# A change to a kernel

A Trainium2 kernel in Tile. Each change is traced through the code before it is run; then its result is given, and at the end why.

## The kernel

This version passes the check below. Parts that the changes do not touch are left out, as marked.

~~~python
import math
from contextlib import ExitStack, nullcontext
import concourse.bass as bass
import concourse.tile as tile
from concourse import mybir
from concourse.bass import ds
from concourse.masks import make_identity
from concourse._compat import with_exitstack
F32 = mybir.dt.float32
I32 = mybir.dt.int32
I16 = mybir.dt.int16
BF16 = mybir.dt.bfloat16
AF = mybir.ActivationFunctionType
ALU = mybir.AluOpType
AX = mybir.AxisListType
PSUM = bass.MemoryType.PSUM
DRAM = bass.MemoryType.DRAM
PE = mybir.EngineType.PE
DVE = mybir.EngineType.DVE
P = 128
N, E, D, M = 12500, 200000, 32, 8
NB = -(-N // P)
NP = NB * P
TAIL = N - (NB - 1) * P
U, GT = 4, 4
C = U * GT
NTICK = -(-E // (C * P))
NT = NTICK * C
NG = NTICK * GT
EP = NT * P
# ... lines 31 to 37 stand in the diff
F0 = 113
S3, S6, S10 = 1 / math.sqrt(3), 1 / math.sqrt(6), 1 / math.sqrt(10)
PW_S, PW_V = 0.17677669529663687, 0.25
INV_SQRT3, TANH_GAIN = 0.5773502691896258, 1.593
class Graph:
    def __init__(self, ctx, tc, a):
        nc = self.nc = tc.nc
        self.tc, self.a = tc, a
        const = ctx.enter_context(tc.tile_pool(name="const", bufs=1))
        self.ident = const.tile([P, P], F32, name="ident")
        make_identity(nc, self.ident)
        self.identb = const.tile([P, P], BF16, name="identb")
        nc.vector.tensor_copy(self.identb, self.ident)
        self.iota = const.tile([P, W * P], F32, name="iota")
        nc.gpsimd.iota(self.iota, pattern=[[1, W * P]], base=0, channel_multiplier=0,
                       allow_small_or_imprecise_dtypes=True)
        self.iotab = const.tile([P, W * P], BF16, name="iotab")
        nc.vector.tensor_copy(self.iotab, self.iota)
        self.pw = const.tile([P, W], F32, name="pw")
        nc.gpsimd.iota(self.pw, pattern=[[P, W]], base=0, channel_multiplier=1,
                       allow_small_or_imprecise_dtypes=True)
        self.dstf = const.tile([P, NG, U], F32, name="dstf")
        self.b0 = const.tile([P, NG], F32, name="b0")
        self.bcur = const.tile([P, NG], F32, name="bcur")
        self.bi = const.tile([1, NG], I32, name="bi")
        self.rel = const.tile([P, NG, U], F32, name="rel")
        self.relf = self.rel.rearrange("p g u -> p (g u)")
        rounds = const.tile([P, 1], I32, name="rounds")
        with tc.tile_pool(name="pre", bufs=1) as pre, \
                tc.tile_pool(name="preps", bufs=2, space=PSUM) as pps:
            dsti = pre.tile([P, NT], I32, name="dsti")
            nc.sync.dma_start(dsti, a["dst_col"])
            nc.vector.tensor_copy(self.dstf.rearrange("p g u -> p (g u)"), dsti)
            blk = pre.tile([P, NG, U], I32, name="blk")
            nc.vector.tensor_single_scalar(blk.rearrange("p g u -> p (g u)"), dsti, 7,
                                           op=ALU.arith_shift_right)
            mn = pre.tile([P, 2, NG], F32, name="mn")
            nc.vector.tensor_reduce(mn[:, 0, :], blk, AX.X, ALU.min)
            nc.vector.tensor_reduce(mn[:, 1, :], blk, AX.X, ALU.max)
            K = NG // 4
            mm = pre.tile([K, 8], F32, name="mm")
            for k in range(2):
                for c in range(4):
                    t = pps.tile([K, P], F32, name="t")
                    nc.tensor.transpose(t, mn[:, k, c * K:(c + 1) * K], self.ident)
                    nc.vector.tensor_reduce(mm[:, k * 4 + c:k * 4 + c + 1], t, AX.X,
                                            ALU.min if k == 0 else ALU.max)
            nc.vector.tensor_sub(mm[:, 4:8], mm[:, 4:8], mm[:, 0:4])
            span = pre.tile([P, NG], F32, name="span")
            for k, o in ((0, self.b0), (1, span)):
                bc = pps.tile([P, NG], F32, name="bc")
                for c in range(4):
                    nc.tensor.matmul(bc[:, c * K:(c + 1) * K],
                                     mm[:, k * 4 + c:k * 4 + c + 1].to_broadcast([K, P]),
                                     self.ident[:K, :K], start=True, stop=True)
                nc.vector.tensor_copy(o, bc)
            widest = pre.tile([P, 1], F32, name="widest")
            nc.vector.tensor_reduce(widest, span, AX.X, ALU.max)
            nc.vector.tensor_copy(rounds, widest)
            nc.vector.tensor_single_scalar(rounds, rounds, 1, op=ALU.arith_shift_right)
# ... lines 98 to 101 left out
    def over_edges(self, name, gathers, tiles, body, engines=(DVE,), before=None, dt=F32, unroll=2,
# ... lines 103 to 105 left out
        width, tdt = gathers[0].shape[1], gathers[0].dtype
        nc.vector.tensor_copy(self.bcur, self.b0)
        with tc.tile_pool(name=f"{name}_pipe", bufs=1) as pool, \
                tc.tile_pool(name=f"{name}_oh", bufs=ohbufs) as ohp, tc.For_i(0, self.rounds, 1):
            self.begin(self.bcur, before)
            nc.vector.tensor_scalar(self.bcur, self.bcur, float(W), float(NB), op0=ALU.add,
                                    op1=ALU.min)
            def load(pipe, s):
                idx = pipe.intermediate_tile([P, ng, C], I32, name="idx")
                nc.sync.dma_start(idx, a["ends"][ds(s, 1), :, 0:ng, :].rearrange("o p n c -> p (o n) c"))
                return idx
            def gather(pipe, s, idx):
                g = pipe.intermediate_tile([P, C, ng, width], tdt, name="g")
                for c in range(C):
                    for k, table in enumerate(gathers):
                        nc.gpsimd.indirect_dma_start(
                            out=g[:, c, k, :], out_offset=None, in_=table[:, :],
                            in_offset=bass.IndirectOffsetOnAxis(ap=idx[:, k, c:c + 1], axis=0))
                got = [g]
                for k, (shape, source) in enumerate(tiles):
                    t = pipe.intermediate_tile(shape, source(0).dtype, name=f"in{k}")
                    nc.sync.dma_start(t, source(s))
                    got.append(t)
# ... lines 129 to 137 left out
            tc.For_i_pipelined([load, gather, compute], 0, NTICK, 1, pool=pool, unroll=unroll,
                               staged_num_bufs=bufs)
    def begin(self, b, before=None):
        nc = self.nc
        nc.vector.tensor_copy(self.bi, b[0:1, :])
        nc.vector.scalar_tensor_tensor(
            self.rel, b[:, :, None].to_broadcast([P, NG, U]), -float(P), self.dstf,
# ... lines 145 to 147 left out
    def straight_on(self, name, table, tiles, steps, order, before=None, between=None, bufs=2):
        nc, tc, a = self.nc, self.tc, self.a
        with tc.tile_pool(name=f"{name}_ix", bufs=1) as one, \
                tc.tile_pool(name=f"{name}_rows", bufs=2) as rows:
            src = one.tile([P, NT], I32, name="src")
            nc.sync.dma_start(src, a["src_col"])
            self.begin(self.b0, before)
            state = {}
            for t in range(NTICK + len(steps)):
                if between is not None:
                    between.clear()
                for k in order:
                    if 0 <= t - 1 - k < NTICK:
                        state[t - 1 - k] = steps[k](t - 1 - k, *state[t - 1 - k])
                if t >= NTICK:
                    continue
                g = rows.tile([P, C, table.shape[1]], table.dtype, name="g", bufs=bufs)
                for c in range(C):
                    with tc.issue_after(between[c]) if between else nullcontext():
                        nc.gpsimd.indirect_dma_start(
                            out=g[:, c, :], out_offset=None, in_=table[:, :],
                            in_offset=bass.IndirectOffsetOnAxis(ap=src[:, t * C + c:t * C + c + 1],
                                                                axis=0))
                got = [g]
                for k, (shape, source, n) in enumerate(tiles):
                    i = rows.tile(shape, source(0).dtype, name=f"in{k}", bufs=n)
                    nc.sync.dma_start(i, source(t))
                    got.append(i)
                state[t] = got
    def block(self, k, after=(), engines=(DVE,)):
        with ExitStack() as stack:
            for i in after:
                stack.enter_context(self.tc.issue_after(i.ins))
            return self.nc.values_load(self.bi[0:1, ds(k, 1)], engines=engines, min_val=0, max_val=NB)
    def onehot(self, pool, k, dt):
        oh = pool.tile([P, U, W * P], dt, name="oh")
        for u in range(U):
            self.nc.vector.tensor_scalar(oh[:, u, :], self.iota if dt is F32 else self.iotab,
                                         self.relf[:, ds(k * U + u, 1)], None, op0=ALU.is_equal)
        return oh
    def add_to_nodes(self, psum, acc, b, oh, feat, width):
        nc = self.nc
        ps = psum.tile([P, W, width], F32, name="ps")
        for h in range(W):
            for u in range(U):
                nc.tensor.matmul(ps[:, h, :], oh[:, u, h * P:(h + 1) * P], feat(u),
                                 start=(u == 0), stop=(u == U - 1))
        to = acc[:, ds(b, W), 0:width]
        return nc.vector.tensor_tensor(to, to, ps, op=ALU.add)
class Counts:
    def __init__(self, ctx, tc, a, gr, dram):
        self.nc, self.tc, self.a, self.gr = tc.nc, tc, a, gr
        self.matrix = dram.tile([NP, 1 << PITCH], BF16, name="matrix")
        self.keyrow = dram.tile([NTICK, C * P], F32, name="keyrow")
        const = ctx.enter_context(tc.tile_pool(name="counts", bufs=1))
        self.flag = const.tile([1, 1], F32, name="flag")
        self.flagi = const.tile([1, 2], I32, name="flagi")
    def order(self, row16):
        nc, tc, a = self.nc, self.tc, self.a
        with tc.tile_pool(name="row", bufs=1) as rp, \
                tc.tile_pool(name="rowps", bufs=1, space=PSUM) as rps:
            dst = rp.tile([NTICK, C, P], I32, name="dst")
            nc.scalar.dma_start(dst.rearrange("s c e -> s (c e)"), a["dst_row"])
            src = rp.tile([NTICK, C, P], I32, name="src")
            nc.scalar.dma_start(src.rearrange("s c e -> s (c e)"), a["src_row"])
            r16 = rp.tile([NTICK, C * P], I16, name="r16")
            nc.vector.tensor_copy(r16, dst.rearrange("s c e -> s (c e)"))
            nc.scalar.dma_start(row16[:, :], r16)
            mn = rp.tile([NTICK, C], F32, name="mn")
# ... lines 217 to 250 stand in the diff
            one = rp.tile([NTICK, 1], F32, name="one")
            nc.vector.memset(one, 1.0)
            ps = rps.tile([1, 1], F32, name="ps")
            nc.tensor.matmul(ps, sums, one, start=True, stop=True)
            nc.vector.tensor_tensor(self.flag, self.gr.rounds_tile, ps, op=ALU.add)
            nc.vector.tensor_scalar(self.flag, self.flag, 1.0, None, op0=ALU.is_equal)
            nc.vector.tensor_copy(self.flagi[:, 0:1], self.flag)
    def simple(self):
        return self.nc.values_load(self.flagi[0:1, 0:1], min_val=0, max_val=1)
    def clear(self, s, zero):
# ... lines 261 to 346 stand in the diff
def split3(nc, pool, name, y, shape, y3=None):
    *outer, n = shape
    if y3 is None:
        y3 = pool.tile([P, *outer, 3, n], BF16, name=f"{name}3")
    r = pool.tile([P, *outer, n], F32, name=f"{name}r")
    nc.scalar.copy(y3[:, :, 0, :], y)
    nc.vector.tensor_tensor(r, y, y3[:, :, 0, :], op=ALU.subtract)
    nc.scalar.copy(y3[:, :, 1, :], r)
    nc.vector.tensor_tensor(y3[:, :, 2, :], r, y3[:, :, 1, :], op=ALU.subtract)
    return y3
def layernorm(tc, x, add):
    nc = tc.nc
    with tc.tile_pool(name="ln", bufs=1) as pool:
        y = pool.tile([P, NB, D], F32, name="y")
        sq = pool.tile([P, NB, D], F32, name="sq")
        m = pool.tile([P, NB], F32, name="m")
        v = pool.tile([P, NB], F32, name="v")
        nc.vector.tensor_add(y, x, add)
        nc.vector.tensor_reduce(m, y, AX.X, ALU.add)
        nc.vector.tensor_scalar(m, m, -1.0 / D, None, op0=ALU.mult)
        nc.vector.tensor_tensor(y, y, m[:, :, None].to_broadcast([P, NB, D]), op=ALU.add)
        nc.scalar.activation(sq, y, AF.Square)
        nc.vector.tensor_reduce(v, sq, AX.X, ALU.add)
        nc.vector.tensor_scalar(v, v, 1.0 / D, EPS, op0=ALU.mult, op1=ALU.add)
        nc.scalar.activation(v, v, AF.Sqrt)
        nc.vector.reciprocal(v, v)
        nc.vector.tensor_tensor(x, y, v[:, :, None].to_broadcast([P, NB, D]), op=ALU.mult)
def store_table(nc, table, x):
    if len(x.shape) == 4:
        x = x.rearrange("p b k d -> p b (k d)")
    to = table.rearrange("(b p) d -> p b d", p=P)
    h = NB // 2
    nc.sync.dma_start(to[:, :h, :], x[:, :h, :])
    nc.scalar.dma_start(to[:, h:, :], x[:, h:, :])
@with_exitstack
def kernel_body(ctx: ExitStack, tc: tile.TileContext, a: dict, out: bass.AP):
    nc = tc.nc
    gr = Graph(ctx, tc, a)
    ident = gr.ident
    node = ctx.enter_context(tc.tile_pool(name="node", bufs=1))
    dram = ctx.enter_context(tc.tile_pool(name="tables", bufs=1, space=DRAM))
    tables = [dram.tile([NP, D], F32, name=f"table{k}") for k in range(2)]
    tables3 = [dram.tile([NP, 3 * D], BF16, name=f"table3_{k}") for k in range(5)]
    row16 = dram.tile([NTICK, C * P], I16, name="row16")
    normal = dram.tile([P, NT * 4], F32, name="normal")
    counts = Counts(ctx, tc, a, gr, dram)
    counts.order(row16)
    x = node.tile([P, NB, D], F32, name="x")
    nc.vector.memset(x[:, NB - 1, :], 0.0)
    half = NB // 2
    for lo, hi in ((0, half), (half, NB - 1)):
        nc.scalar.dma_start(x[:, lo:hi, :],
                            a["x"][lo * P:hi * P, :].rearrange("(b p) d -> p b d", p=P))
    nc.scalar.dma_start(x[:TAIL, NB - 1, :], a["x"][(NB - 1) * P:N, :])
    deg = node.tile([P, NB], F32, name="deg")
    dinv = node.tile([P, NB], F32, name="dinv")
    with tc.tile_pool(name="l0a", bufs=1) as outer:
        acc = outer.tile([P, NB, D + 1], F32, name="acc")
        with tc.tile_pool(name="l0", bufs=1) as one, tc.tile_pool(name="l0w", bufs=2) as work:
# ... lines 406 to 412 left out
            with tc.tile_pool(name="l0ps", bufs=4, space=PSUM) as psum:
                done = []
                zero = one.tile([P, DC], BF16, name="zero")
                nc.vector.memset(zero, 0.0)
                def body(s, gx, sh, block, onehot):
                    counts.clear(s, zero)
# ... lines 419 to 430 left out
                    def cols(t, lo, n):
                        return t[:, :, lo:lo + n][:, :, :, None].to_broadcast([P, C, n, M])
                    def view(lo):
                        return ft[:, :, lo:lo + 3 * M].rearrange("p c (k m) -> p c k m", m=M)
                    prod(ft[:, :, 0:D], gx, sh[:, :, 0:1].to_broadcast([P, C, D]))
                    prod(view(32), f0[:, :, None, :].to_broadcast([P, C, 3, M]), cols(s1, 0, 3))
                    t3 = work.tile([P, C, M, 3], F32, name="t3")
                    prod(t3.rearrange("p c m j -> p c j m"), fx[:, :, 0:3, :], cols(s1, 0, 3))
                    nc.vector.tensor_reduce(ft[:, :, 56:64], t3, AX.X, ALU.add)
# ... lines 440 to 443 left out
                    nc.vector.tensor_tensor(view(64), ta, tb, op=ALU.subtract)
                    a9 = work.tile([P, C, 9], F32, name="a9")
                    for lo, step, k in ((1, 2, 1), (2, 4, 0), (5, 2, 3)):
                        nc.scalar.copy(a9[:, :, lo:lo + step + 1:step],
                                       sh[:, :, 4 + k:5 + k].to_broadcast([P, C, 2]))
                    nc.scalar.mul(a9[:, :, 4:5], sh[:, :, 6:7], 2 * S3)
                    for at, op in ((0, ALU.subtract), (8, ALU.add)):
                        nc.vector.scalar_tensor_tensor(a9[:, :, at:at + 1], sh[:, :, 6:7], -S3,
                                                       sh[:, :, 8:9], op0=ALU.mult, op1=op)
                    tc_ = work.tile([P, C, 3, M], F32, name="tc")
                    for j in range(3):
                        o = (ta, tb, tc_)[j]
                        prod(o, fx[:, :, j:j + 1, :].to_broadcast([P, C, 3, M]), cols(a9, 3 * j, 3))
                    nc.vector.tensor_tensor(ta, ta, tb, op=ALU.add)
                    nc.vector.tensor_tensor(view(88), ta, tc_, op=ALU.add)
                    for q in range(GT):
                        b, oh = block(q), onehot(q)
                        ps = psum.tile([F0, W * P], F32, name="psT")
                        for u in range(U):
                            nc.tensor.matmul(ps, ft[:, q * U + u, :], oh[:, u, :], start=(u == 0),
                                             stop=(u == U - 1))
                        to = accT[:, ds(b * P, W * P)]
                        done.append(nc.vector.tensor_tensor(to, to, ps, op=ALU.add))
                def sh(s):
                    return a["sh"][ds(s, 1)].rearrange("o p c k -> p (o c) k")
                with tc.If(counts.simple() > 0) as way:
                    done.clear()
                    with tc.tile_pool(name="l0oh", bufs=3) as ohp:
                        gr.straight_on("l0", a["x"], [([P, C, 9], sh, 4)], [lambda s, g, t: body(
                            s, g, t, lambda q: gr.block(s * GT + q, done[-LA:][:1]),
                            lambda q: gr.onehot(ohp, s * GT + q, F32))], (0,), bufs=4)
                with way.Else():
                    gr.over_edges("l0", [a["x"]], [([P, C, 9], sh)],
                                  lambda s, g, rest, block, onehot: body(s, g[:, :, 0, :], rest[0],
                                                                         block, onehot))
            with tc.tile_pool(name="l0ps2", bufs=2, space=PSUM) as psum:
                per = 14
                for b in range(0, NB, per):
                    ps = psum.tile([P, per, D + 1], F32, name="pn")
                    for k in range(per):
                        nc.tensor.matmul(ps[:, k, :], accT[:, (b + k) * P:(b + k + 1) * P], wbig,
                                         start=True, stop=True)
                    nc.scalar.copy(acc[:, b:b + per, :], ps)
# ... lines 487 to 490 left out
    counts.build()
    stack = node.tile([3 * D, D], F32, name="stack")
    nc.vector.tensor_tensor(stack, ident[:3 * D, 0:D], ident[:3 * D, D:2 * D], op=ALU.add)
    nc.vector.tensor_tensor(stack, stack, ident[:3 * D, 2 * D:3 * D], op=ALU.add)
    def sums(name, table, y3, t):
        with tc.If(counts.good > 0) as way:
            with tc.tile_pool(name=f"{name}f", bufs=1) as one, \
                    tc.tile_pool(name=f"{name}g", bufs=4) as rows, \
                    tc.tile_pool(name=f"{name}m", bufs=4) as mats, \
                    tc.tile_pool(name=f"{name}o", bufs=3) as ohp, \
                    tc.tile_pool(name=f"{name}d", bufs=1, space=PSUM) as psd, \
                    tc.tile_pool(name=f"{name}p", bufs=2, space=PSUM) as psum:
                src = one.tile([P, (NTICK - ST) * C], I32, name="src")
                nc.sync.dma_start(src, a["src_col"][:, ST * C:])
                nc.vector.tensor_copy(gr.bi, gr.b0[0:1, :])
                nc.vector.scalar_tensor_tensor(
                    gr.rel, gr.b0[:, :, None].to_broadcast([P, NG, U]), -float(P), gr.dstf,
                    op0=ALU.mult, op1=ALU.add)
                acc = one.tile([P, NBW - BF, 3 * D], F32, name="acc")
# ... lines 510 to 513 left out
                units = [(h, b) for h in range(DC // CH) for b in range(NB)]
                banks = []
                def dense(h, b):
# ... lines 517 to 519 left out
                    (nc.sync, nc.scalar)[b % 2].dma_start(
                        m, counts.matrix[b * P:(b + 1) * P, h * CH:(h + 1) * CH])
# ... lines 522 to 529 left out
                    for k in range(0, CH // P, per):
                        pt = psum.tile([P, per, D], F32, name="pt", tag="ps")
# ... lines 532 to 536 left out
                for s in range(ST, NTICK):
                    g = rows.tile([P, C, 3 * D], BF16, name="g")
                    for c in range(C):
                        at = (s - ST) * C + c
                        nc.gpsimd.indirect_dma_start(
                            out=g[:, c, :], out_offset=None, in_=table[:, :],
                            in_offset=bass.IndirectOffsetOnAxis(ap=src[:, at:at + 1], axis=0))
                    until = len(units) * (s - ST + 1) // (NTICK - ST)
# ... lines 545 to 547 left out
                    for q in range(GT):
                        k = s * GT + q
                        with tc.issue_after(ends[-LA].ins) if len(ends) >= LA else nullcontext():
                            b = nc.values_load(gr.bi[0:1, k:k + 1], engines=(DVE,), min_val=BF,
                                               max_val=NB)
                        oh = ohp.tile([P, U, W * P], BF16, name="oh")
                        for u in range(U):
                            nc.vector.tensor_scalar(oh[:, u, :], gr.iotab, gr.rel[:, k, u:u + 1], None,
                                                    op0=ALU.is_equal)
                        ends.append(gr.add_to_nodes(psum, acc, b - BF, oh,
# ... lines 558 to 561 left out
                e = DC // P
                nc.vector.tensor_copy(t[:, e:, :], acc[:, e - BF:NB - BF, 0:D])
                nc.vector.tensor_tensor(t[:, BF:e, :], t[:, BF:e, :], acc[:, 0:e - BF, 0:D], op=ALU.add)
        with way.Else():
            with tc.tile_pool(name=f"{name}s", bufs=1) as one, \
                    tc.tile_pool(name=f"{name}ps", bufs=4, space=PSUM) as psum:
                acc3 = one.tile([P, NBW, 3 * D], F32, name="acc3")
                def body(s, g, rest, block, onehot):
                    for q in range(GT):
                        gr.add_to_nodes(psum, acc3, block(q), onehot(q),
                                        lambda u: g[:, q * U + u, 0, :], 3 * D)
                nc.vector.memset(acc3, 0.0)
                gr.over_edges(name, [table], [], body, dt=BF16, unroll=4)
                nc.vector.tensor_tensor(t, acc3[:, 0:NB, 0:D], acc3[:, 0:NB, D:2 * D], op=ALU.add)
                nc.vector.tensor_tensor(t, t, acc3[:, 0:NB, 2 * D:], op=ALU.add)
    with tc.tile_pool(name="l1", bufs=1) as one, ExitStack() as after:
# ... lines 578 to 584 left out
        nc.sync.dma_start(bch, a["cheb_b"][None, :].to_broadcast([P, D]))
        bsd = one.tile([P, 2, D], F32, name="bsd")
        nc.sync.dma_start(bsd[:, 0, :], a["gat_b_src"][None, :].to_broadcast([P, D]))
        nc.sync.dma_start(bsd[:, 1, :], a["gat_b_dst"][None, :].to_broadcast([P, D]))
        attn = one.tile([P, D], F32, name="attn")
        nc.sync.dma_start(attn, a["gat_attn"].to_broadcast([P, D]))
        lam = one.tile([P, 1], F32, name="lam")
        nc.sync.dma_start(lam, a["lambda_max"][None, :].to_broadcast([P, 1]))
# ... lines 593 to 597 left out
        with tc.tile_pool(name="cheb", bufs=1) as cp:
            X = cp.tile([P, NB, 3 * D], F32, name="X")
            t = cp.tile([P, NB, D], F32, name="t")
            y3 = cp.tile([P, NB, 3, D], BF16, name="y3")
            dinv_b = dinv[:, :, None].to_broadcast([P, NB, D])
            for layer in range(2):
                nc.scalar.copy(X[:, :, 0:D], x if layer == 0 else h)
                for k in range(2):
                    xk = X[:, :, k * D:(k + 1) * D]
                    xn = X[:, :, (k + 1) * D:(k + 2) * D]
                    nc.vector.tensor_tensor(t, xk, dinv_b, op=ALU.mult)
                    table = tables3[2 * layer + k]
                    with tc.tile_pool(name=f"sp{layer}{k}", bufs=1) as sp:
                        store_table(nc, table, split3(nc, sp, "y", t, (NB, D), y3))
# ... lines 612 to 616 left out
                    if k == 1:
                        nc.vector.tensor_tensor(xn, xn, X[:, :, 0:D], op=ALU.subtract)
                with tc.tile_pool(name=f"mm{layer}", bufs=3) as work, \
                        tc.tile_pool(name=f"mmps{layer}", bufs=2, space=PSUM) as psum:
                    for b in range(0, NB, 4):
                        n = min(4, NB - b)
                        pt = psum.tile([3 * D, 4, P], F32, name="pt")
                        for k in range(n):
                            nc.tensor.transpose(pt[:, k, :], X[:, b + k, :], ident)
# ... lines 626 to 630 left out
                        nc.vector.tensor_tensor(h[:, b:b + n, :], po[:, :n, :],
                                                bch[:, None, :].to_broadcast([P, n, D]), op=ALU.add)
                    nc.vector.scalar_tensor_tensor(h, h, 0.01, h, op0=ALU.mult, op1=ALU.max)
        att = after.enter_context(tc.tile_pool(name="att", bufs=1))
        fd3 = att.tile([P, NBW, 3, D], BF16, name="fd3")
        nc.vector.memset(fd3[:, NB:, :, :], 0.0)
        with tc.tile_pool(name="gmm", bufs=3) as work, \
                tc.tile_pool(name="gmmps", bufs=2, space=PSUM) as psum:
            fs = work.tile([P, NB, D], F32, name="fs", bufs=1)
            fd = work.tile([P, NB, D], F32, name="fd", bufs=1)
            for b in range(0, NB, 4):
                n = min(4, NB - b)
                pt = psum.tile([D, 4, P], F32, name="pt")
                for k in range(n):
                    nc.tensor.transpose(pt[:, k, :], h[:, b + k, :], ident)
# ... lines 646 to 651 left out
                for k, o in ((0, fs), (1, fd)):
                    nc.vector.tensor_tensor(o[:, b:b + n, :], po[:, :n, k, :],
                                            bsd[:, k:k + 1, :].to_broadcast([P, n, D]), op=ALU.add)
            store_table(nc, tables[0], fs)
            split3(nc, work, "fd", fd, (NB, D), fd3[:, 0:NB])
        mx = att.tile([P, NBW], F32, name="mx")
        nc.vector.memset(mx, LOW)
        acc3 = att.tile([P, NBW, 3 * (D + 1)], F32, name="acc3")
        nc.vector.memset(acc3, 0.0)
        ncol = att.tile([P, NG, W], F32, name="ncol")
        ncolf = ncol.rearrange("p g w -> p (g w)")
        sel = att.tile([3 * C, C, P], BF16, name="sel")
        with tc.tile_pool(name="selp", bufs=1) as sp:
            m = sp.tile([3 * C, C], F32, name="m")
            nc.vector.tensor_tensor(m, ident[:3 * C, 0:C], ident[:3 * C, C:2 * C], op=ALU.add)
            nc.vector.tensor_tensor(m, m, ident[:3 * C, 2 * C:3 * C], op=ALU.add)
            nc.vector.tensor_copy(sel, m[:, :, None].to_broadcast([3 * C, C, P]))
        def before(bcur):
            for w in range(W):
                nc.vector.tensor_scalar(ncol[:, :, w], bcur, float(P), gr.pw[:, w:w + 1],
                                        op0=ALU.mult, op1=ALU.add)
        def attend(name, over, deep):
            with tc.tile_pool(name=f"{name}w", bufs=2) as work, \
                    tc.tile_pool(name=f"{name}o", bufs=deep) as keep, \
                    tc.tile_pool(name=f"{name}pr", bufs=2, space=PSUM) as psr, \
                    tc.tile_pool(name=f"{name}pp", bufs=1, space=PSUM) as psp:
                last = []
                def prep(s, gx, row):
                    oht = keep.tile([P, GT, W, U * P], BF16, name="oht")
                    pf = work.tile([P, C, 3, D], F32, name="pf", bufs=1)
                    for q in range(GT):
                        for w in range(W):
                            i = nc.vector.tensor_scalar(
                                oht[:, q, w, :], row[:, q * U * P:(q + 1) * U * P],
                                ncolf[:, ds((s * GT + q) * W + w, 1)], None, op0=ALU.is_equal)
                        b = gr.block(s * GT + q, [i, *last], (PE,))
                        ps = psp.tile([P, U, 3 * D], F32, name="pf")
                        for u in range(U):
                            for w in range(W):
                                i = nc.tensor.matmul(
                                    ps[:, u, :], oht[:, q, w, u * P:(u + 1) * P],
                                    fd3[:, ds(b + w, 1)].rearrange("p o k d -> p (o k d)"),
                                    start=(w == 0), stop=(w == W - 1))
                        last[:] = [i] if isinstance(s, int) or q < GT - 1 else []
                        nc.scalar.copy(pf[:, q * U:(q + 1) * U],
                                       ps.rearrange("p u (k d) -> p u k d", k=3))
# ... lines 698 to 702 left out
                    nc.vector.tensor_tensor(z, z, attn[:, None, :].to_broadcast([P, C, D]), op=ALU.mult)
                    lg = keep.tile([P, 1, C], F32, name="lg")
                    nc.vector.tensor_reduce(lg[:, 0, :], z, AX.X, ALU.add)
                    l3 = split3(nc, work, "l", lg, (1, C))
                    pt = psp.tile([3 * C, P], BF16, name="pt")
                    nc.tensor.transpose(pt, l3.rearrange("p o k c -> p (o k c)"), gr.identb)
# ... lines 709 to 711 left out
                def main(s, gx, oht, lg, lt):
                    mo = work.tile([P, GT * W, 1], F32, name="mo")
                    mw = work.tile([P, GT * W, 1], F32, name="mw")
                    for q in range(GT):
# ... lines 716 to 721 left out
                        b = gr.block(s * GT + q, [i])
                        here = mx[:, ds(b, W)]
# ... lines 724 to 732 left out
                def post(s, gx, oht, lg, mo, mw):
                    nc.vector.tensor_tensor(mo, mo, mw, op=ALU.subtract)
# ... lines 735 to 743 left out
                    nc.vector.tensor_reduce(lm, pm, AX.X, ALU.add)
                    nc.vector.tensor_tensor(lm, lg[:, 0, :], lm, op=ALU.subtract)
# ... lines 746 to 748 left out
                    i = nc.vector.tensor_tensor(ft[:, :, 0:D], gx,
                                                ft[:, :, D:D + 1].to_broadcast([P, C, D]), op=ALU.mult)
                    f3 = split3(nc, work, "ft", ft, (C, D + 1))
                    for q in range(GT):
                        po = psp.tile([P, U, W * P], BF16, name="po")
                        for u in range(U):
                            for w in range(W):
                                nc.tensor.transpose(po[:, u, w * P:(w + 1) * P],
                                                    oht[:, q, w, u * P:(u + 1) * P], gr.identb)
                        oh = work.tile([P, U, W * P], BF16, name="oh")
                        nc.scalar.copy(oh, po)
                        b = gr.block(s * GT + q, [i])
                        ps = psp.tile([P, W, 3 * (D + 1)], F32, name="ps", bufs=2)
# ... lines 762 to 766 left out
                        for w in range(W):
                            to = acc3[:, ds(b + w, 1), :].rearrange("p o f -> p (o f)")
# ... lines 769 to 792 left out
    with tc.tile_pool(name="l2a", bufs=1) as outer:
        acc3 = outer.tile([P, NBW, 3 * D], F32, name="acc3")
        nc.vector.memset(acc3, 0.0)
        with tc.tile_pool(name="l2", bufs=1) as one:
# ... lines 797 to 804 left out
            with tc.tile_pool(name="w2p", bufs=1) as wp:
# ... lines 806 to 826 left out
            with tc.tile_pool(name="nv", bufs=1) as np_:
# ... lines 828 to 848 left out
            def gated(name, over):
                with tc.tile_pool(name=f"{name}w", bufs=2) as work, \
                        tc.tile_pool(name=f"{name}v", bufs=1) as work1, \
                        tc.tile_pool(name=f"{name}oh", bufs=2 * GT) as ohp, \
                        tc.tile_pool(name=f"{name}pw", bufs=2, space=PSUM) as psw, \
                        tc.tile_pool(name=f"{name}pp", bufs=1, space=PSUM) as psp:
                    products, last = [], []
                    def prep(s, g, row, emb, n):
# ... lines 857 to 859 left out
                        for q in range(GT):
# ... lines 861 to 867 left out
                            ps = psp.tile([P, U, 3 * D], F32, name="pd")
# ... lines 869 to 874 left out
                            at = (q % 2) * U
# ... lines 876 to 997 left out
    with tc.tile_pool(name="l3s", bufs=1) as one:
        t = one.tile([P, NB, D], F32, name="t")
        y3 = one.tile([P, NB, 3, D], BF16, name="y3")
        with tc.tile_pool(name="sp3", bufs=1) as sp:
# ... lines 1002 to 1006 left out
def _layout(i):
    import numpy as np
    def edges(v, pad):
# ... lines 1010 to 1015 left out
    src, dst = edges(i["src"], 0), edges(i["dst"], NP - 1)
# ... lines 1017 to 1024 left out
        for lo, c in ((32, 2), (64, 4), (88, 5)):
# ... lines 1026 to 1078 left out
~~~

## The check

Each version is built for the chip and then run in the instruction-level simulator with its race detector on. The run must end, and the outputs must be finite and agree with the reference within bounds. A version can fail by a data race, a semaphore race, a deadlock, NaN or inf, wrong values, a read of memory that it has not written, or a refusal by the build. The simulator fills memory that was never written with NaN and refuses most reads of bytes that still belong to an earlier tile. Tile gives a tile its slot at its first write; tiles of one tag take their slots in the order in which the code first writes them, while other ready work may be reordered; a deadlock over slots is found when the kernel is built.

## Change 1, to the kernel above

~~~diff
--- before.py
+++ after.py
@@ -31,7 +31,8 @@
 W = 2
 NBW = NB + W
 ST, DC, CH, PITCH, BF = 68, 6144, 3072, 13, 46
-KT = 17
+SA, KT = 10, 16
+KEY = 512
 LA = 8
 LOW = -1.0e30
 EPS = 1e-5
@@ -217,34 +218,46 @@
             mx = rp.tile([NTICK, C], F32, name="mx")
             nc.vector.tensor_reduce(mn, dst, AX.X, ALU.min)
             nc.vector.tensor_reduce(mx, dst, AX.X, ALU.max)
-            gm = rp.tile([NTICK, GT], F32, name="gm")
-            nc.vector.tensor_reduce(gm, mn.rearrange("s (q u) -> s q u", u=U), AX.X, ALU.min)
-            gi = rp.tile([NTICK, GT], I32, name="gi")
-            nc.vector.tensor_copy(gi, gm)
-            nc.vector.tensor_single_scalar(gi, gi, 7, op=ALU.arith_shift_right)
-            nc.vector.tensor_scalar(gm, gi, float(P), None, op0=ALU.mult)
-            key = rp.tile([NTICK, GT, U * P], F32, name="key")
-            nc.vector.tensor_tensor(key, dst.rearrange("s (q u) e -> s q (u e)", u=U),
-                                    gm[:, :, None].to_broadcast([NTICK, GT, U * P]), op=ALU.subtract)
-            nc.vector.scalar_tensor_tensor(key, src.rearrange("s (q u) e -> s q (u e)", u=U),
-                                           float(W * P), key, op0=ALU.mult, op1=ALU.add)
-            nc.scalar.dma_start(self.keyrow[:, :], key.rearrange("s q e -> s (q e)"))
-            nx = rp.tile([NTICK, C], F32, name="nx")
+            key = rp.tile([NTICK, C * P], I32, name="key")
+            nc.vector.tensor_single_scalar(key, dst.rearrange("s c e -> s (c e)"), KEY - 1,
+                                           op=ALU.bitwise_and)
+            keyf = rp.tile([NTICK, C * P], F32, name="keyf")
+            nc.vector.scalar_tensor_tensor(keyf, src.rearrange("s c e -> s (c e)"), float(KEY), key,
+                                           op0=ALU.mult, op1=ALU.add)
+            nc.scalar.dma_start(self.keyrow[:, :], keyf)
+            nx = rp.tile([NTICK, 2 * C], F32, name="nx")
             nc.vector.memset(nx, 1.0e9)
-            nc.sync.dma_start(nx[0:NTICK - 1, :], mn[1:NTICK, :])
-            early = rp.tile([NTICK, 2], F32, name="early")
-            nc.gpsimd.iota(early[:, 0:1], pattern=[[0, 1]], base=0, channel_multiplier=1,
+            nc.vector.tensor_copy(nx[:, 0:C], mn)
+            nc.sync.dma_start(nx[0:NTICK - 1, C:], mn[1:NTICK, :])
+            mxn = rp.tile([NTICK, C], F32, name="mxn")
+            nc.vector.memset(mxn, 0.0)
+            nc.vector.tensor_copy(mxn[:, 0:C - 1], mx[:, 1:C])
+            nc.scalar.dma_start(mxn[0:NTICK - 1, C - 1:C], mx[1:NTICK, 0:1])
+            tick = rp.tile([NTICK, 1], F32, name="tick")
+            nc.gpsimd.iota(tick, pattern=[[0, 1]], base=0, channel_multiplier=1,
                            allow_small_or_imprecise_dtypes=True)
-            nc.vector.tensor_scalar(early[:, 1:2], early[:, 0:1], float(ST), None, op0=ALU.is_ge)
-            nc.vector.tensor_scalar(early[:, 0:1], early[:, 0:1], float(ST), None, op0=ALU.is_lt)
-            bad = rp.tile([NTICK, 4, C], F32, name="bad")
-            nc.vector.tensor_tensor(bad[:, 0, 0:C - 1], mx[:, 0:C - 1], mn[:, 1:C], op=ALU.is_gt)
-            nc.vector.tensor_tensor(bad[:, 0, C - 1:C], mx[:, C - 1:C], nx[:, 0:1], op=ALU.is_gt)
-            nc.vector.tensor_tensor(bad[:, 1, :], mx, nx, op=ALU.is_ge)
-            nc.vector.tensor_scalar(bad[:, 1, :], bad[:, 1, :], early[:, 0:1], None, op0=ALU.mult)
-            nc.vector.tensor_scalar(bad[:, 2, :], mx, float(DC), early[:, 0:1], op0=ALU.is_ge,
+            of = rp.tile([NTICK, 5], F32, name="of")
+            nc.vector.tensor_scalar(of[:, 0:1], tick, float(SA), None, op0=ALU.is_lt)
+            nc.vector.tensor_scalar(of[:, 1:2], tick, float(ST), None, op0=ALU.is_lt)
+            nc.vector.tensor_tensor(of[:, 2:3], of[:, 1:2], of[:, 0:1], op=ALU.subtract)
+            nc.vector.tensor_scalar(of[:, 3:4], tick, float(ST), None, op0=ALU.is_ge)
+            nc.vector.tensor_scalar(of[:, 4:5], tick, float(SA - 1), of[:, 2:3], op0=ALU.is_equal,
+                                    op1=ALU.add)
+            bad = rp.tile([NTICK, 6, C], F32, name="bad")
+            nc.vector.tensor_tensor(bad[:, 0, :], mx, nx[:, 1:C + 1], op=ALU.is_gt)
+            nc.vector.tensor_tensor(bad[:, 1, :], mx, nx[:, C:], op=ALU.is_ge)
+            nc.vector.tensor_scalar(bad[:, 1, :], bad[:, 1, :], of[:, 0:1], None, op0=ALU.mult)
+            nc.vector.tensor_tensor(bad[:, 2, :], mx, nx[:, 2:C + 2], op=ALU.is_ge)
+            nc.vector.tensor_scalar(bad[:, 2, 0:C - 1], bad[:, 2, 0:C - 1], of[:, 2:3], None,
+                                    op0=ALU.mult)
+            nc.vector.tensor_scalar(bad[:, 2, C - 1:C], bad[:, 2, C - 1:C], of[:, 4:5], None,
+                                    op0=ALU.mult)
+            nc.vector.tensor_scalar(bad[:, 3, :], mx, float(DC), of[:, 1:2], op0=ALU.is_ge,
                                     op1=ALU.mult)
-            nc.vector.tensor_scalar(bad[:, 3, :], mn, float(BF * P), early[:, 1:2], op0=ALU.is_lt,
+            nc.vector.tensor_scalar(bad[:, 4, :], mn, float(BF * P), of[:, 3:4], op0=ALU.is_lt,
+                                    op1=ALU.mult)
+            nc.vector.tensor_tensor(mxn, mxn, mn, op=ALU.subtract)
+            nc.vector.tensor_scalar(bad[:, 5, :], mxn, float(KEY), of[:, 1:2], op0=ALU.is_ge,
                                     op1=ALU.mult)
             sums = rp.tile([NTICK, 1], F32, name="sums")
             nc.vector.tensor_reduce(sums, bad.rearrange("s k c -> s (k c)"), AX.X, ALU.add)
@@ -261,86 +274,118 @@
         self.nc.scalar.dma_start(self.matrix[ds(s * P, P), 0:DC], zero)
     def build(self):
         nc, tc, a, gr = self.nc, self.tc, self.a, self.gr
+        T0, T1 = SA * C, ST * C
         with tc.tile_pool(name="cnt", bufs=1) as one, tc.tile_pool(name="cntw", bufs=2) as work, \
                 tc.tile_pool(name="cntps", bufs=1, space=PSUM) as psum:
-            val = one.tile([P, C, ST], BF16, name="val")
+            val = one.tile([P, T1], BF16, name="val")
             nc.vector.memset(val, 0.0)
             with tc.If(self.simple() > 0):
-                src = one.tile([P, NT], I32, name="src")
-                nc.sync.dma_start(src, a["src_col"])
-                dst = one.tile([P, NT], I32, name="dst")
-                nc.scalar.dma_start(dst, a["dst_col"])
-                key = one.tile([P, NT], F32, name="key")
-                nc.vector.scalar_tensor_tensor(
-                    key.rearrange("p (g u) -> p g u", u=U), gr.b0[:, :, None].to_broadcast([P, NG, U]),
-                    -float(P), gr.dstf, op0=ALU.mult, op1=ALU.add)
-                nc.vector.scalar_tensor_tensor(key, src, float(W * P), key, op0=ALU.mult, op1=ALU.add)
-                nc.vector.tensor_single_scalar(src, src, PITCH, op=ALU.logical_shift_left)
-                nc.vector.tensor_tensor(src, src, dst, op=ALU.bitwise_or)
-                spare = one.tile([P, -(-ST // 32), 32], I32, name="spare")
-                nc.gpsimd.iota(spare, pattern=[[-(1 << PITCH) // P, -(-ST // 32)], [1, 32]],
+                src = one.tile([P, T1], I32, name="src")
+                nc.sync.dma_start(src, a["src_col"][:, 0:T1])
+                dst = one.tile([P, T1], I32, name="dst")
+                nc.scalar.dma_start(dst, a["dst_col"][:, 0:T1])
+                key = one.tile([P, T1], F32, name="key")
+                low = one.tile([P, T1], I32, name="low")
+                nc.vector.tensor_single_scalar(low, dst, KEY - 1, op=ALU.bitwise_and)
+                nc.vector.scalar_tensor_tensor(key, src, float(KEY), low, op0=ALU.mult, op1=ALU.add)
+                at = one.tile([P, T1], I32, name="at")
+                nc.vector.tensor_single_scalar(at, src, PITCH, op=ALU.logical_shift_left)
+                nc.vector.tensor_tensor(at, at, dst, op=ALU.bitwise_or)
+                spare = one.tile([P, 16, KT], I32, name="spare")
+                nc.gpsimd.iota(spare, pattern=[[-(1 << PITCH) // P, 16], [1, KT]],
                                base=((NP - 1) << PITCH) // P, channel_multiplier=0)
                 lane = one.tile([P, 1], I32, name="lane")
                 nc.gpsimd.iota(lane, pattern=[[0, 1]], base=0, channel_multiplier=1)
-                spare = spare.rearrange("p r j -> p (r j)")
                 nc.vector.tensor_single_scalar(spare, spare, 7, op=ALU.logical_shift_left)
-                nc.vector.tensor_tensor(spare, spare, lane.to_broadcast(spare.shape), op=ALU.bitwise_or)
-                for c in range(C):
-                    to = src.rearrange("p (s c) -> p c s", c=C)[:, c, 0:ST]
-                    nc.vector.tensor_tensor(to, to, spare[:, 0:ST], op=ALU.bitwise_xor)
+                nc.vector.tensor_tensor(spare, spare, lane[:, :, None].to_broadcast([P, 16, KT]),
+                                        op=ALU.bitwise_or)
+                MANY = 512
                 wgt = one.tile([P, P], F32, name="wgt")
                 nc.gpsimd.iota(wgt, pattern=[[1, P]], base=0, channel_multiplier=-1,
                                allow_small_or_imprecise_dtypes=True)
-                nc.vector.tensor_scalar(wgt, wgt, 0.0, 255.0, op0=ALU.is_lt, op1=ALU.mult)
+                nc.vector.tensor_scalar(wgt, wgt, 0.0, float(MANY - 1), op0=ALU.is_lt, op1=ALU.mult)
                 wgtb = one.tile([P, P], BF16, name="wgtb")
-                nc.vector.tensor_scalar(wgtb, wgt, 1.0, None, op0=ALU.add)
-                idx = one.tile([P, C, ST], I32, name="idx")
+                nc.vector.tensor_scalar(wgtb, wgt, 1.0, float(MANY), op0=ALU.add, op1=ALU.min)
+                idx = one.tile([P, T1], I32, name="idx")
                 flat = self.matrix.rearrange("n (d o) -> (n d) o", o=1)
+                keys = self.keyrow.rearrange("s e -> (s e)")[None]
+                def place(eq, others, tiles, sp):
+                    k = eq.shape[1]
+                    nc.vector.tensor_tensor(eq[:, :, 0], eq[:, :, 0],
+                                            wgtb[:, None, :].to_broadcast([P, k, P]), op=ALU.mult)
+                    n = work.tile([P, k], F32, name=f"n{others}")
+                    nc.vector.tensor_reduce(n, eq.rearrange("p k o e -> p k (o e)"), AX.X, ALU.add)
+                    nc.vector.scalar_tensor_tensor(tiles(val), n, float(MANY), n, op0=ALU.is_lt,
+                                                   op1=ALU.mult)
+                    first = work.tile([P, k], I32, name=f"first{others}")
+                    nc.vector.tensor_scalar(first, n, float(MANY), -1.0, op0=ALU.is_lt, op1=ALU.mult)
+                    to = work.tile([P, k], I32, name=f"to{others}")
+                    nc.vector.tensor_tensor(to, tiles(at), sp, op=ALU.bitwise_xor)
+                    nc.vector.tensor_tensor(to, to, first, op=ALU.bitwise_and)
+                    nc.vector.tensor_tensor(tiles(idx), to, sp, op=ALU.bitwise_xor)
+                def scatter(t, **kw):
+                    i = nc.gpsimd.indirect_dma_start(
+                        out=flat, out_offset=bass.IndirectOffsetOnAxis(ap=idx[:, t:t + 1], axis=0),
+                        in_=val[:, t:t + 1], in_offset=None, **kw).ins
+                    tc.stamp_issue_order_token(i, "counts")
+                    tc.declare_no_dep(i, group="written", reason="other places, or the same value")
+                    return i
                 last = []
-                for c in range(C):
-                    now = []
-                    for s in range(0, ST, KT):
-                        row = work.tile([P, KT, P], F32, name="row")
-                        nc.sync.dma_start(row, self.keyrow.rearrange("s (c e) -> s c e", e=P)
-                                          [s:s + KT, c, :][None].to_broadcast([P, KT, P]))
-                        own = key.rearrange("p (s c) -> p s c", c=C)[:, s:s + KT, c:c + 1]
-                        eq = work.tile([P, KT, P], BF16, name="eq")
-                        nc.vector.tensor_tensor(eq, row, own.to_broadcast([P, KT, P]), op=ALU.is_equal)
-                        nc.vector.tensor_tensor(eq, eq, wgtb[:, None, :].to_broadcast([P, KT, P]),
-                                                op=ALU.mult)
-                        n = work.tile([P, KT], F32, name="n")
-                        nc.vector.tensor_reduce(n, eq, AX.X, ALU.add)
-                        nc.vector.scalar_tensor_tensor(val[:, c, s:s + KT], n, 256.0, n, op0=ALU.is_lt,
-                                                       op1=ALU.mult)
-                        first = work.tile([P, KT], I32, name="first")
-                        nc.vector.tensor_scalar(first, n, 256.0, -1.0, op0=ALU.is_lt, op1=ALU.mult)
-                        nc.vector.tensor_tensor(
-                            first, first, src.rearrange("p (s c) -> p c s", c=C)[:, c, s:s + KT],
-                            op=ALU.bitwise_and)
-                        nc.vector.tensor_tensor(idx[:, c, s:s + KT], first, spare[:, s:s + KT],
-                                                op=ALU.bitwise_xor)
-                        for j in range(s, s + KT):
-                            i = nc.gpsimd.indirect_dma_start(
-                                out=flat, out_offset=bass.IndirectOffsetOnAxis(
-                                    ap=idx[:, c, j:j + 1], axis=0),
-                                in_=val[:, c, j:j + 1], in_offset=None, compute_op=ALU.add).ins
-                            tc.stamp_issue_order_token(i, "counts")
-                            tc.declare_no_dep(i, group=f"counts{c}", reason="other places")
-                            tc.add_to_no_dep_group(f"counts{c}", i)
-                            if not now:
-                                for e in last:
-                                    tc.add_manual_dep(i, e.name, mybir.DependencyInfo(
-                                        mybir.DependencyClass.Sync, mybir.DependencyReason.DATA),
-                                        reason="a node's edges may be in the next tile")
-                            now.append(i)
+                for b in range((T1 - T0) // KT):
+                    t = T0 + b * KT
+                    row = work.tile([P, KT + 2, P], F32, name="row")
+                    lo, hi = int(t == T0), KT + 2 - (t + KT == T1)
+                    nc.sync.dma_start(row[:, lo:hi].rearrange("p k e -> p (k e)"),
+                                      keys[:, (t - 1 + lo) * P:(t - 1 + hi) * P]
+                                      .to_broadcast([P, (hi - lo) * P]))
+                    for o in range(0, lo):
+                        nc.vector.memset(row[:, o, :], -1.0)
+                    for o in range(hi, KT + 2):
+                        nc.vector.memset(row[:, o, :], -1.0)
+                    eq = work.tile([P, KT, 3, P], BF16, name="eq")
+                    for o, k in ((1, 0), (0, 1), (2, 2)):
+                        nc.vector.tensor_tensor(eq[:, :, k], row[:, o:o + KT], key[:, t:t + KT, None]
+                                                .to_broadcast([P, KT, P]), op=ALU.is_equal)
+                    place(eq, 2, lambda v: v[:, t:t + KT], spare[:, b % 8])
+                    for k in range(KT):
+                        i = scatter(t + k)
+                        tc.declare_no_dep(i, group="added", reason="other places")
+                        if t + k > T0:
+                            tc.add_to_no_dep_group("written", i)
+                        else:
+                            last = [i]
+                    if b % 3 or b // 3 >= C:
+                        continue
+                    c, now = b // 3, []
+                    row = work.tile([P, SA, P], F32, name="early")
+                    nc.scalar.dma_start(row, self.keyrow.rearrange("s (c e) -> s c e", e=P)
+                                        [0:SA, c, :][None].to_broadcast([P, SA, P]))
+                    eq = work.tile([P, SA, 1, P], BF16, name="eqe")
+                    nc.vector.tensor_tensor(eq[:, :, 0], row, key[:, c:T0:C, None]
+                                            .to_broadcast([P, SA, P]), op=ALU.is_equal)
+                    place(eq, 0, lambda v: v[:, c:T0:C], spare[:, 8 + c % 8, 0:SA])
+                    for t in range(c, T0, C):
+                        i = scatter(t, compute_op=ALU.add)
+                        tc.declare_no_dep(i, group=f"added{c}", reason="other places")
+                        tc.add_to_no_dep_group(f"added{c}", i)
+                        tc.add_to_no_dep_group("added", i)
+                        if not now:
+                            for e in last:
+                                tc.add_manual_dep(i, e.name, mybir.DependencyInfo(
+                                    mybir.DependencyClass.Sync, mybir.DependencyReason.DATA),
+                                    reason="a node's edges may be in the next tile")
+                        now.append(i)
                     last = now
-            most = one.tile([P, 1], F32, name="most")
-            nc.vector.tensor_reduce(most, val.rearrange("p c s -> p (c s)"), AX.X, ALU.max)
+            most = one.tile([P, 2], F32, name="most")
+            nc.vector.tensor_reduce(most[:, 0:1], val[:, 0:T0], AX.X, ALU.max)
+            nc.vector.tensor_reduce(most[:, 1:2], val[:, T0:T1], AX.X, ALU.max)
+            nc.vector.scalar_tensor_tensor(most[:, 0:1], most[:, 0:1], float(C), most[:, 1:2],
+                                           op0=ALU.mult, op1=ALU.max)
             ps = psum.tile([1, P], F32, name="ps")
-            nc.tensor.transpose(ps, most, gr.ident)
+            nc.tensor.transpose(ps, most[:, 0:1], gr.ident)
             m = one.tile([1, 1], F32, name="m")
             nc.vector.tensor_reduce(m, ps, AX.X, ALU.max)
-            nc.vector.tensor_scalar(m, m, 16.0, None, op0=ALU.is_le)
+            nc.vector.tensor_scalar(m, m, 256.0, None, op0=ALU.is_le)
             nc.vector.tensor_tensor(self.flag, self.flag, m, op=ALU.mult)
             nc.vector.tensor_copy(self.flagi[:, 1:2], self.flag)
             self.good = nc.values_load(self.flagi[0:1, 1:2], min_val=0, max_val=1)
~~~

### Trace

1. Hunks in order.
- Constants: `KT` 17 becomes 16; new `SA` = 10, `KEY` = 512.
- `order`: key becomes `src*512 + (dst & 511)` in `keyf`; `nx` widens to [98, 32]; new `mxn`, `tick`, `of`; `bad` has 6 rows.
- `build`: `val`, `idx`, `src`, `dst`, `key`, `low`, `at` are [P, T1]; `spare` is [P, 16, 16]; `MANY` = 512; plain scatters for tiles T0..T1-1, those above T0 in group "written", accumulating scatters for tiles 0..T0-1 in groups "added"; new tags `early`, `eqe`, `n*`, `first*`, `to*`; `most` is [P, 2], limit 256.

2. Numbers. C = 16, NTICK = ceil(200000/2048) = 98, NB = 98, NP = 12544, T0 = 160, T1 = 1088. The loop runs 928/16 = 58 trips. Early passes fire at b = 0, 3, ..., 45, giving c = 0..15. The largest key is 12499*512+511, about 6.4M, exact in fp32.

3. `order`, writes before reads. `nx` is memset whole, then `nx[:, 0:C]` and `nx[0:97, C:]` are written; reads go to column C+2 = 18 and `C:`, inside 32. `mxn` is memset whole before two partial writes. `of` columns 0, 1 precede 2, and 2 precedes 4. All six rows of `bad` are written over C columns. `bitwise_and` runs I32 to I32. `scalar_tensor_tensor(keyf, src, 512.0, key)` takes two I32 streams, which VectorE converts to fp32. Nothing is read unwritten.

4. Which path runs? With sorted `dst` and about 16 edges per node, a tile covers about 8 nodes; 1088 tiles reach node 8700 if spread evenly, against `DC` = 6144. That disagrees unless the degrees are uneven; the inputs and `_layout` are left out. `BF*P` = 5888 and `DC` bracket tick 68, so the constants were fitted to about 139264/6000 = 23 edges per node there. The fast path is taken as the likely one; the new checks 2 and 5 only send more inputs to the fallback.

5. Halo loads. b = 0: t = 160, lo = 1, hi = 18; keys of tiles 160..176 go to `row[:, 1:18]`, `row[:, 0]` is memset to -1. b = 30: t = 640, lo = 0, hi = 18, tiles 639..656. b = 57: t = 1072, t+KT = 1088, hi = 17, tiles 1071..1087, `row[:, 17]` memset. `eq[:, :, 0]` compares with `row[:, 1:17]` (own), slot 1 with `row[:, 0:16]` (previous), slot 2 with `row[:, 2:18]` (next). Every slot read is written.

6. Weights. The iota gives j − p; `is_lt 0` times 511, plus 1, is 512 for j < p and 1 otherwise, both exact in bf16. `n` ≥ 512 marks a later duplicate in the tile. A first occurrence has n ≤ 128+256 = 384 < 512. `idx = ((at^sp) & first) ^ sp` is `at` for first, `sp` otherwise, with `val` 0. In the early pass `t` is rebound after `place` has used its lambda, and the next trip resets it.

7. Spare places. `spare[p, r, j]` = (12543−r)·8192 + 128j + p: rows 12528..12543, all above N; column at most 15·128+127 = 2047 < 6144, so inside what `clear` zeroes (98 ticks × 128 rows). Lanes differ, so indices are unique within one DMA. Plain scatters use r = 0..7, accumulating ones r = 8..15 with j < 10.

8. Values across tiles. An edge pair in tiles t and t+1 gets own+next from t and previous+own from t+1. Check 2 (`mx >= nx[:, 2:C+2]` is bad) forbids a node spanning three tiles in ticks 10..67, so both write the same count. Check 5 keeps two adjacent tiles within 512 nodes, so equal keys mean equal `dst`. At the boundary, a node may span tiles 159 and 160 only (`of[:, 4:5]` covers tick 9, c = 15); check 2 is off for tile 158, but a node in 158, 159, 160 would need every edge of 159, and its adds at c = 14, 15 still accumulate. Tile 160 writes its part plainly, the early tiles add. Bound: early sums ≤ 16·max ≤ 256, exact in bf16.

9. Order of the accumulates. `last = [i]` holds the scatter of tile 160; the first add of c = 0 waits on it with a Sync edge, and the rest of the group follow on the GpSimd queue behind that wait. Each later c waits on all of c−1. The Trainium skill, "DMA: Bandwidth & Descriptors", requires the completion wait for an accumulate beside another access; the chain supplies it. Check 1 keeps tiles of one c in different ticks on different nodes. The add of tile 159 (c = 15) is chained back to tile 160.

10. Plain against accumulate. Each add is exempted from "written" (tiles 161 up), each plain scatter from "added". Can they meet? Tile 159 ends below tile 161's minimum by step 8; earlier tiles, by sorting, no higher. Spare rows are disjoint. No common address.

11. Plain against plain. Every scatter runs `tc.declare_no_dep(i, group="written", reason="other places, or the same value")`, and tiles above 160 join that group. Do two of them write the same bytes? Case one: a (src, dst) pair repeated in tiles t and t+1, both first in their tile, writes `at` twice. Case two: `spare[:, b % 8]` repeats every 8 trips; tile t+k of trip b and of trip b+8 hit the same place if lane p is a duplicate in both. Both need repeated edges in the input; with about 23 edges per node over 12500 sources, about 3 repeated pairs per 128-edge tile is too high: 5.5 nodes × 253 pairs / 12500 ≈ 0.1 per tile. Over 928 tiles that is about 100 repeats; a share near one in ten straddles a boundary, so case one is likely to occur. Completion order is not FIFO, the dependency is waived, and `idx`, `val` are single tiles with no slot reuse, so inside a trip no wait separates scatter t from t+1 above tile 160. Tile 160 is outside the group but is still a single tile. A further hardware concern: 2-byte writes to neighbouring elements are read-modify-write below 512 B per the same skill page, which does not say that neighbours are harmed. The written values agree, so the data is right; whether the race detector excuses a declared pair or same-value writes is not printed. By the check's definition these are two unordered DRAM writes.

12. Space. `cntw` per slot: row 9216, eq 12288, early 5120, eqe 2560 B, times 2 is about 58 KiB; `cnt` about 26 KiB, smaller than before. No pressure. PSUM is unchanged: `ps` [1, 128]. After the `If`, `most` reads `val`, memset outside the branch.

13. Weighing. Build legality, initialisation and arithmetic close in steps 3 to 10. The open item is step 11: same-address plain scatters with the dependency waived on purpose, occurring only for repeated edges. The removed code chained every pair that could share a place; the new code does not. That is the only fault found, likely present in the data, and a data race on `matrix` is the forecast, with a pass possible if the waiver is honoured.

Verdict before the run: it fails with a data race (chance of passing: 45 in 100).

### Result

The version failed with a data race.

~~~text
RaceCondition: Single-core race (core 0)
WRITE(matrix_167) without proper synchronization with prior op WRITE(matrix_167) that updates DMASW2_49 to 3152, but this WRITE only waited on DMASW2_49 >= 3136. Both are SDMA packets (numbered per (queue, engine) ring, over the whole run, in the order their producers registered them): prior is packet #1570 on SWDGE queue 0 (qPoolDynamic) engine 15; current is packet #1571 on SWDGE queue 0 (qPoolDynamic) engine 3: different SDMA engines of one queue, and nothing but a waited semaphore orders packets across engines. Remedy: wait the earlier DMA's semaphore before issuing the later one, or keep  [cut]
Prior Instruction I-17586 :  PL DMACopy wait:S[DMASW2_49]>=3136 out=[dt.bfloat16@matrix_167_set:[[1, 102760448], [1, 1]]] in=[dt.bfloat16@val_17518_set+163:[[1088, 128], [1, 1]], dt.int32@idx_17557_set+163:[[1088, 128], [1, 1]], R[Pool_last_index_17584]] queue=qPoolDynamic mode=Copy oob_is_err=True cce_op=AluOpType.bypass single_packet=False ant_dge_precooked=False  update:S[DMASW2_49]+=16
Current Instruction I-17589 :  PL DMACopy wait:S[DMASW3_49]>=3136 out=[dt.bfloat16@matrix_167_set:[[1, 102760448], [1, 1]]] in=[dt.bfloat16@val_17518_set+164:[[1088, 128], [1, 1]], dt.int32@idx_17557_set+164:[[1088, 128], [1, 1]], R[Pool_last_index_17587]] queue=qPoolDynamic mode=Copy oob_is_err=True cce_op=AluOpType.bypass single_packet=False ant_dge_precooked=False  update:S[DMASW3_49]+=16
~~~

## Trying a fix

Step 11, case one: WRITE(matrix_167) packets #1570 and #1571 belong to tiles 163 and 164 (`val`, `idx` +163, +164), on engines 15 and 3, likely for one repeated pair. `declare_no_dep` waives the wait. A repair must leave each pair one writer, the earlier tile.

~~~diff
--- before.py
+++ after.py
@@ -347,4 +347,6 @@
                         nc.vector.tensor_tensor(eq[:, :, k], row[:, o:o + KT], key[:, t:t + KT, None]
                                                 .to_broadcast([P, KT, P]), op=ALU.is_equal)
+                    nc.vector.tensor_scalar(eq[:, :, 1], eq[:, :, 1], float(MANY), None,
+                                            op0=ALU.mult)
                     place(eq, 2, lambda v: v[:, t:t + KT], spare[:, b % 8])
                     for k in range(KT):
~~~

A match in the previous tile now adds 512, so the later tile sends zero to its spare place. The earlier tile already counts own plus next, at most 256, so counts stay whole. No space is added. More lanes use spare places, repeated only 128 plain scatters later; the message's semaphore waits likely order those. A hidden value or race fault after this one is the remaining risk. Chance of passing: 80 in 100.

The patched version passed the check.

The run confirms that the two scatters no longer collide; a chip run was not made. The patch cures the fault: only the earlier tile writes a repeated pair, and the scatters keep their overlap. "A repair must leave each pair one writer, the earlier tile" is too strong: the later tile or a wait would also serve. Reuse of `spare[:, b % 8]` stays, and its order through the waits remains likely, not proven.

## Why change 1 failed

The rule comes from the message, and the Trainium skill, "DMA: Bandwidth & Descriptors", agrees: only a waited semaphore orders DMA packets across engines. Before the change, only tiles of one `c` in different ticks shared a no-dependency group, and each next group waited on the whole of `last`, so adjacent tiles never had scatters in flight together without order.

Both writes carry the same count by the code, so likely only the checker objects; chip not run.

The trace in hindsight. Step 11, case one, decided it: a repeated pair "both first in their tile, writes `at` twice".

Step 12 is false in "`cnt` about 26 KiB, smaller than before": six 4352 B tiles, `val` 2176, `spare` 1024, `wgt` and `wgtb` 768 give 30080 B, against 26496 B before, so it grew. The verdict is unaffected.

Step 4 guessed the fast path from left-out inputs, and step 11 guessed the rate of repeats. The result settles that the fast path ran and that two adjacent tiles collide, not the rate. It also shows that the detector excuses neither a declared pair nor, if the values agree as the code says, equal values. Case two stands in the patched version and was not reported there.

To carry over. When a change waives the dependency between indirect scatters, check that no two scatters in flight together can name the same destination element, duplicates across adjacent tiles included. The race detector did not accept "the same value" as a reason.
